# A change to a kernel

A Trainium2 kernel in raw Bass. Each change is traced through the code before it is run; then its result is given, and at the end why.

## The inputs

From the reference program:

~~~python
kernel_name = 'mk_dlrm_tower_d1_rec_r8_ea4f64'
~~~

The reference program's inputs, by name, type and shape:

~~~text
dense_ctx: float32 [1024, 16]
ids: int32 [1024, 32]
tbl_0: float32 [1000, 16]
tbl_1: float32 [12500, 16]
tbl_2: float32 [125000, 16]
tbl_3: float32 [12500, 16]
tbl_4: float32 [125000, 16]
tbl_5: float32 [1250, 16]
tbl_6: float32 [1000, 16]
tbl_7: float32 [1000, 16]
tbl_8: float32 [1250, 16]
tbl_9: float32 [125000, 16]
tbl_10: float32 [1000, 16]
tbl_11: float32 [12500, 16]
tbl_12: float32 [125000, 16]
tbl_13: float32 [125000, 16]
tbl_14: float32 [1000, 16]
tbl_15: float32 [1250, 16]
tbl_16: float32 [125000, 16]
tbl_17: float32 [12500, 16]
tbl_18: float32 [125000, 16]
tbl_19: float32 [12500, 16]
tbl_20: float32 [1000, 16]
tbl_21: float32 [12500, 16]
tbl_22: float32 [125000, 16]
tbl_23: float32 [125000, 16]
tbl_24: float32 [125000, 16]
tbl_25: float32 [1000, 16]
tbl_26: float32 [125000, 16]
tbl_27: float32 [1000, 16]
tbl_28: float32 [1250, 16]
tbl_29: float32 [1000, 16]
tbl_30: float32 [125000, 16]
tbl_31: float32 [12500, 16]
W_top1: float32 [208, 512]
b_top1: float32 [512]
W_top2: float32 [512, 256]
b_top2: float32 [256]
W_top3: float32 [256, 1]
L0_rec_W0: float32 [32, 32, 64]
L0_rec_W1: float32 [32, 64, 64]
L0_rec_W2: float32 [32, 64, 64]
~~~

## The kernel

This version passes the check below. Lines that stand in the diff are not repeated here, as marked.

~~~python
from contextlib import ExitStack
import concourse.bass as bass
from concourse import mybir
F32 = mybir.dt.float32
I32 = mybir.dt.int32
U32 = mybir.dt.uint32
ALU = mybir.AluOpType
RELU = mybir.ActivationFunctionType.Relu
SQUARE = mybir.ActivationFunctionType.Square
AX_X = mybir.AxisListType.X
B, M, D = 1024, 32, 16
K = 64
Q = 4
CHUNK = 512
PAIR = 2 * CHUNK
NP = B * D // PAIR
BP = PAIR // D
BC = CHUNK // D
# ... lines 19 to 53 stand in the diff
            return ctx.enter_context(nc.sbuf_tensor(name, shape, dt))
        def pb(name, shape):
# ... lines 56 to 67 stand in the diff
        wa_sb = sb("wa_sb", [128, ST, K])
        wb_sb = sb("wb_sb", [128, ST, K])
# ... lines 70 to 78 stand in the diff
        wt3_sb = sb("wt3_sb", [128, F2 // 128])
        state = [sb(f"state{l}", [128, CHUNK]) for l in range(3)]
# ... lines 81 to 88 stand in the diff
        wt2_sb = m_rep[:, spare + 2, :].rearrange("p (c f) -> p c f", f=F2)
        wt1a = m_rep[:, spare + 3, 0:F1]
        wt1b = m_rep[0:K + NCTX, spare + 3, F1:2 * F1]
        h1 = prod[:, 0:2, :, :].rearrange("p a b c -> p (a b) c")
        h2 = prod[:, 2, :, :]
        y_sb = prod[0:1, 3, 0, :]
        rep = [pb(f"rep{v}", [128, PAIR]) for v in range(2)]
# ... lines 96 to 102 stand in the diff
        w1_in = sem("w1_in")
        w2_in = sem("w2_in")
        top_in = sem("top_in")
        rows_ready = sem("rows_ready")
        w0_summed = sem("w0_summed")
        w0_ready = sem("w0_ready")
        diag_summed = sem("diag_summed")
# ... lines 110 to 122 stand in the diff
        xb_ready = sem("xb_ready")
        unit_ready = sem("unit_ready")
        unit_used = sem("unit_used")
        pool_ready = sem("pool_ready")
        pool_used = sem("pool_used")
        state_ready = [sem(f"state_ready{l}") for l in range(3)]
        z_ready = [sem(f"z_ready{l}") for l in range(3)]
        z_in = [sem(f"z_in{i}") for i in range(2)]
        top_ready = sem("top_ready")
        top_read = sem("top_read")
        y_ready = sem("y_ready")
        out_done = sem("out_done")
# ... lines 135 to 145 stand in the diff
            sp.dma_start(ids_sb[:, :], ids).then_inc(ids_in, 16)
# ... lines 147 to 170 stand in the diff
            for half in range(2):
                ps = slice(NP // 2 * half, NP // 2 * half + NP // 2)
                for l, dst in ((0, z01[0:K, :]), (1, z01[K:2 * K, :]), (2, z2c[0:K, :])):
                    sp.wait_ge(z_ready[l], ps.stop)
                    v = dst.rearrange("k (p a b) -> k p a b", a=2, b=BC)
                    for a in range(2):
                        sp.dma_start(v[:, ps, a, :], z_sb[l][K * a:K * a + K, ps, :]).then_inc(z_in[half], 16)
            sp.wait_ge(y_ready, Q)
            sp.dma_start(out.rearrange("b one -> one b"), y_sb).then_inc(out_done, 16)
            sp.wait_ge(out_done, 16)
        @block.gpsimd
        def _(pool):
            def gather(p, first, count):
                after(pool, x0_stored, 16 * (p - 1))
                for g in range(first, first + count):
                    pool.indirect_dma_start(
# ... lines 187 to 254 stand in the diff
                        sum_d(1, NP - 1)
                    if u == 1 and l == 1 and p > 1:
                        sum_d(2, p - 2)
                    if u == 1 and i == NS - 1:
                        sum_d(2, NP - 2)
            sum_d(2, NP - 1)
            dve.wait_ge(top_ready, 2 * (F1 + F2) // 128 + 1)
            for j in range(2, Q):
                nc.vector.tensor_copy(y_sb[:, B // Q * j:B // Q * j + B // Q],
                                      top[0][M * j:M * j + 1, 0:B // Q]).then_inc(y_ready, 1)
        @block.scalar
# ... lines 266 to 321 stand in the diff
                for mt in range(F1 // 128):
                    act.wait_ge(top_ready, g + 1)
                    nc.scalar.activation(h1[:, mt, CHUNK * half:CHUNK * half + CHUNK], top[g % 4], RELU,
                                         bias=b1_sb[:, mt:mt + 1]).then_inc(top_read, 1)
                    g += 1
            for half in range(2):
                for mt in range(F2 // 128):
                    act.wait_ge(top_ready, g + 1)
                    nc.scalar.activation(h2[:, mt, CHUNK * half:CHUNK * half + CHUNK], top[g % 4], RELU,
                                         bias=b2_sb[:, mt:mt + 1]).then_inc(top_read, 1)
                    g += 1
            act.wait_ge(top_ready, g + 1)
            for j in range(2):
                nc.scalar.copy(y_sb[:, B // Q * j:B // Q * j + B // Q],
                               top[0][M * j:M * j + 1, 0:B // Q]).then_inc(y_ready, 1)
# ... lines 337 to 463 stand in the diff
                pe.wait_ge(z_in[half], 6 * 16)
                cols = slice(CHUNK * half, CHUNK * half + CHUNK)
                for mt in range(F1 // 128):
                    f = slice(128 * mt, 128 * mt + 128)
                    after(pe, top_read, g - 3)
                    nc.tensor.matmul(top[g % 4], wt1a[:, f], z01[:, cols], start=True, stop=False)
                    nc.tensor.matmul(top[g % 4], wt1b[:, f], z2c[:, cols], start=False, stop=True).then_inc(top_ready, 1)
                    g += 1
            for half in range(2):
                cols = slice(CHUNK * half, CHUNK * half + CHUNK)
                for mt in range(F2 // 128):
                    pe.wait_ge(top_read, max(g - 3, (half + 1) * (F1 // 128)))
                    for kt in range(F1 // 128):
                        last = nc.tensor.matmul(top[g % 4], wt2_sb[:, kt, 128 * mt:128 * mt + 128], h1[:, kt, cols],
                                                start=kt == 0, stop=kt == F1 // 128 - 1)
                    last.then_inc(top_ready, 1)
                    g += 1
            pe.wait_ge(top_read, g)
            for kt in range(F2 // 128):
                for j in range(Q):
                    last = nc.tensor.matmul(top[0][M * j:M * j + 1, 0:B // Q], wt3_sb[:, kt:kt + 1],
                                            h2[:, kt, B // Q * j:B // Q * j + B // Q],
                                            start=kt == 0, stop=kt == F2 // 128 - 1)
            last.then_inc(top_ready, 1)
def kernel(**inputs):
    import numpy as np
    import concourse.bacc as bacc
    from concourse.bass_utils import run_bass_kernel_spmd
    nc = bacc.Bacc("TRN2", target_bir_lowering=False, num_devices=1)
    tbls = [np.asarray(inputs[f"tbl_{f}"]) for f in range(M)]
# ... lines 494 to 511 stand in the diff
    args = {
        "ids": ids,
# ... lines 514 to 524 stand in the diff
        "bt1": by_column(inputs["b_top1"], F1 // 128),
        "wt2": np.asarray(inputs["W_top2"]).reshape(F1 // 128, 128, F2).transpose(1, 0, 2),
        "bt2": by_column(inputs["b_top2"], F2 // 128),
        "wt3": by_column(inputs["W_top3"], F2 // 128),
        "dense": np.asarray(inputs["dense_ctx"]).T,
    }
    arrays, aps = {}, []
    for name, a in args.items():
        a = np.ascontiguousarray(a)
        arrays[f"in_{name}"] = a
        aps.append(nc.dram_tensor(f"in_{name}", a.shape, mybir.dt.from_np(a.dtype), kind="ExternalInput").ap())
    aps.append(nc.dram_tensor("out_y", (B, 1), F32, kind="ExternalOutput").ap())
    build(nc, *aps)
    r = run_bass_kernel_spmd(nc, [arrays], core_ids=[0])
    return r.results[0]["out_y"]
~~~

## The check

Each version is built for the chip and then run in the instruction-level simulator with its race detector on. The run must end, and the outputs must be finite and agree with the reference within bounds. A version can fail by a data race, a semaphore race, a deadlock, NaN or inf, wrong values, a read of memory that it has not written, or a refusal by the build. The simulator fills memory that was never written with NaN and refuses most reads of bytes that still belong to an earlier tile.

## Change 1, to the kernel above

~~~diff
--- before.py
+++ after.py
@@ -19,35 +19,32 @@
 GPP = BP // Q
 T = M // Q
 ST = 4
-EDGE = 256
+XT = 2
+QB = 2
 RING = 4
-QB = 2
+POOL_RING = 2
 M_BUFS = 3
-POOL_FROM = 3
+POOL_FROM = 2
 F1, F2 = 512, 256
 NCTX = 16
 SLOTS = [(1, 0)]
 for _p in range(1, NP):
-    SLOTS += [(1, _p)] + ([(2, _p - 1)] if _p > 0 else [])
+    SLOTS += [(1, _p), (2, _p - 1)]
 SLOTS += [(2, NP - 1)]
 NS = len(SLOTS)
 SLOT_OF = {s: i for i, s in enumerate(SLOTS)}
-def pool_in(i):
-    return i >= POOL_FROM
 def v0_units(i):
-    return 3 if pool_in(i) else 4
-def slot_units(i):
-    return v0_units(i) + 4
+    return 3 if i >= POOL_FROM else 4
 UNIT_BASE = [0]
 for _i in range(NS):
-    UNIT_BASE.append(UNIT_BASE[-1] + slot_units(_i))
-def next_layer0(i):
-    l, p = SLOTS[i]
-    return p + 1 if l == 1 and p + 1 < NP else None
-LATE = 2
-def pool_before(i):
-    return 2 * max(i - POOL_FROM, 0)
-def build(nc, ids, limits, tables, wa, wb, wd, sel, selt, rsel, w1, w2, wt1, bt1, wt2, bt2, wt3, dense, out):
+    UNIT_BASE.append(UNIT_BASE[-1] + v0_units(_i) + 4)
+POOL_SEQ = [("x", 2)]
+for _i in range(POOL_FROM, NS):
+    POOL_SEQ.append(("u", _i))
+    if SLOTS[_i][0] == 1 and SLOTS[_i][1] + 1 < NP:
+        POOL_SEQ.append(("x", SLOTS[_i][1] + 1))
+POOL_AT = {s: i for i, s in enumerate(POOL_SEQ)}
+def build(nc, ids, limits, tables, wa, wb, wd, sel, selt, w1, w2, wt1, bt1, wt2, bt2, wt3, dense, out):
     ctx = ExitStack()
     with ctx:
         def sb(name, shape, dt=F32):
@@ -56,12 +53,14 @@
             return ctx.enter_context(nc.psum_tensor(name, shape, F32))
         def sem(name):
             return ctx.enter_context(nc.semaphore(name))
-        x0_dram = nc.dram_tensor("x0_scratch", [NP, M, PAIR], F32).ap()
+        x0_dram = nc.dram_tensor("x0_scratch", [NP, 2 * M, PAIR], F32).ap()
         ids_sb = sb("ids_sb", [128, NP * GPP], I32)
         lim_sb = sb("lim_sb", [128, 2])
         rows_sb = sb("rows_sb", [128, NP * GPP], U32)
         gath = [sb(f"gath{i}", [128, GPP, D]) for i in range(2)]
         x0c = [sb(f"x0c{i}", [2 * M, CHUNK]) for i in range(2)]
+        x_rep = sb("x_rep", [128, PAIR])
+        x_rot = sb("x_rot", [128, XT, PAIR])
         xsq = sb("xsq", [2 * M, CHUNK])
         sums_sq = sb("sums_sq", [128, QB, PAIR])
         m_rep = sb("m_rep", [128, M_BUFS * T, PAIR])
@@ -70,9 +69,8 @@
         w0_sb = sb("w0_sb", [128, ST, K])
         wd_sb = sb("wd_sb", [2 * M, K])
         wdiag_sb = sb("wdiag_sb", [2 * M, K])
-        sel_sb = sb("sel_sb", [2 * M, ST, 128])
-        selt_sb = sb("selt_sb", [128, ST, 2 * M])
-        rsel_sb = sb("rsel_sb", [128, 128])
+        sel_sb = sb("sel_sb", [2 * M, QB, 128])
+        selt_sb = sb("selt_sb", [128, QB, 2 * M])
         w_sb = [None, sb("w1_sb", [128, 2, T, K]), sb("w2_sb", [128, 2, T, K])]
         b1_sb = sb("b1_sb", [128, F1 // 128])
         b2_sb = sb("b2_sb", [128, F2 // 128])
@@ -81,8 +79,7 @@
         z_sb = [sb(f"z{l}_sb", [128, NP, BC]) for l in range(3)]
         xb = [sb(f"xb{i}", [128, PAIR]) for i in range(2)]
         prod = sb("prod", [128, RING, 2, PAIR])
-        prod_pool = sb("prod_pool", [128, 2, 2, PAIR])
-        prod_edge = sb("prod_edge", [128, 2, 2, EDGE])
+        prod_pool = sb("prod_pool", [128, POOL_RING, 2, PAIR])
         spare = (NP - 3) % M_BUFS * T
         z01 = m_rep[:, spare, :]
         z2c = m_rep[0:K + NCTX, spare + 1, :]
@@ -96,7 +93,8 @@
         acc1 = pb("acc1", [128, CHUNK])
         acc2 = pb("acc2", [128, CHUNK])
         pair_sum = pb("pair_sum", [128, PAIR])
-        acc_of = [acc2, acc1, acc2]
+        acc0 = pair_sum[:, 0:CHUNK]
+        acc_of = [acc0, acc1, acc2]
         top = [rep[0][:, 0:CHUNK], rep[0][:, CHUNK:PAIR], rep[1][:, 0:CHUNK], rep[1][:, CHUNK:PAIR]]
         ids_in = sem("ids_in")
         w0_in = sem("w0_in")
@@ -110,13 +108,15 @@
         diag_ready = sem("diag_ready")
         gathered = [sem(f"gathered{i}") for i in range(2)]
         x0_stored = sem("x0_stored")
-        x_in = [sem(f"x_in{i}") for i in range(2)]
-        m_first = [sem(f"m_first{j}") for j in range(T // 2)]
-        m_in = [sem(f"m_in{i}") for i in range(M_BUFS)]
+        x0c_in = [sem(f"x0c_in{i}") for i in range(2)]
+        x_in = sem("x_in")
+        m_in = [[sem(f"m_in{i}_{j}") for j in range(T // 2)] for i in range(M_BUFS)]
         sums_ready = sem("sums_ready")
         sq_ready = sem("sq_ready")
         sq_used = sem("sq_used")
         xsq_ready = sem("xsq_ready")
+        first_x = sem("first_x")
+        first_rep = sem("first_rep")
         l0_done = sem("l0_done")
         rep0_ready = sem("rep0_ready")
         rep1_ready = sem("rep1_ready")
@@ -135,11 +135,20 @@
         def after(eng, s, count):
             if count > 0:
                 eng.wait_ge(s, count)
-        def m_tiles(p, t, n, lo=0, hi=PAIR):
+        def m_tiles(p, t, n):
             first = p % M_BUFS * T + t
-            return m_rep[:, first:first + n, lo:hi]
-        def m_loaded(p):
-            return 64 * (p // M_BUFS + (0 if p % M_BUFS == 0 else 1))
+            return m_rep[:, first:first + n, :]
+        def m_loaded(eng, p, j):
+            eng.wait_ge(m_in[p % M_BUFS][j], 16 * (p // M_BUFS + 1))
+        def x_multiplied(eng, p):
+            if p < 2:
+                eng.wait_ge(first_x, p + 1)
+            else:
+                eng.wait_ge(pool_ready, POOL_AT[("x", p)] + 1)
+        def slot_read(eng, i):
+            eng.wait_ge(unit_ready, UNIT_BASE[i + 1])
+            if i >= POOL_FROM:
+                eng.wait_ge(pool_ready, POOL_AT[("u", i)] + 1)
         block = ctx.enter_context(nc.Block())
         @block.sync
         def _(sp):
@@ -147,24 +156,30 @@
             sp.dma_start(lim_sb[:, :], limits).then_inc(ids_in, 16)
             for p in range(NP):
                 sp.wait_ge(gathered[p % 2], 16 * GPP * (p // 2 + 1))
-                flat = x0_dram[p].rearrange("m c -> (m c)").rearrange("(r c) -> r c", c=PAIR // Q)
-                sp.dma_start(flat, gath[p % 2][:, :, :].rearrange("r g d -> r (g d)")).then_inc(x0_stored, 16)
+                dst = x0_dram[p].rearrange("(again m) c -> again (m c)", again=2).rearrange("again (r c) -> r again c", c=PAIR // Q)
+                src = gath[p % 2][:, :, :].rearrange("r g d -> r (g d)")
+                sp.dma_start(dst, src[:, None, :].to_broadcast([128, 2, PAIR // Q])).then_inc(x0_stored, 16)
                 sp.wait_ge(x0_stored, 16 * (p + 1))
                 after(sp, l0_done, p - 1)
                 for a in range(2):
                     sp.dma_start(x0c[p % 2][M * a:M * a + M, :],
-                                 x0_dram[p, :, CHUNK * a:CHUNK * a + CHUNK]).then_inc(x_in[p % 2], 16)
+                                 x0_dram[p, 0:M, CHUNK * a:CHUNK * a + CHUNK]).then_inc(x0c_in[p % 2], 16)
+                if p > 0:
+                    x_multiplied(sp, p - 1)
+                rows = x0_dram[p, 0:1, :]
+                src = bass.AP(rows.tensor, rows.offset, [[0, Q], [PAIR, M], [1, PAIR]])
+                sp.dma_start(x_rep[:, :], src).then_inc(x_in, 16)
+                for t in range(XT):
+                    rows = x0_dram[p, 1 + Q * t:2 + Q * t, :]
+                    src = bass.AP(rows.tensor, rows.offset, [[PAIR, Q], [PAIR, M], [1, PAIR]])
+                    sp.dma_start(x_rot[:, t, :], src).then_inc(x_in, 16)
                 if p >= M_BUFS:
-                    last = SLOT_OF[(2, p - M_BUFS)]
-                    sp.wait_ge(unit_ready, UNIT_BASE[last + 1])
-                    after(sp, pool_ready, pool_before(last + 1))
+                    slot_read(sp, SLOT_OF[(2, p - M_BUFS)])
                 for j in range(T // 2):
                     rows = x0_dram[p, 2 * j:2 * j + 1, :]
-                    src = bass.AP(rows.tensor, rows.offset, [[0, M], [T * PAIR, Q], [1, 2 * PAIR]])
-                    sp.dma_start(m_tiles(p, 2 * j, 2), src).then_inc(m_first[j] if p == 0 else m_in[p % M_BUFS], 16)
-            last = SLOT_OF[(2, NP - 3)]
-            sp.wait_ge(unit_ready, UNIT_BASE[last + 1])
-            sp.wait_ge(pool_ready, pool_before(last + 1))
+                    src = bass.AP(rows.tensor, rows.offset, [[T * PAIR, Q], [0, M], [1, 2 * PAIR]])
+                    sp.dma_start(m_tiles(p, 2 * j, 2), src).then_inc(m_in[p % M_BUFS][j], 16)
+            slot_read(sp, SLOT_OF[(2, NP - 3)])
             for src, dst in ((wt1[0:2 * K, :], wt1a), (wt1[2 * K:3 * K + NCTX, :], wt1b), (wt2, wt2_sb), (wt3, wt3_sb[:, :]),
                              (bt1, b1_sb[:, :]), (bt2, b2_sb[:, :]), (dense, z2c[K:K + NCTX, :])):
                 sp.dma_start(dst, src).then_inc(top_in, 16)
@@ -187,68 +202,95 @@
                         out=gath[p % 2][:, g, :], out_offset=None, in_=tables,
                         in_offset=bass.IndirectOffsetOnAxis(ap=rows_sb[:, p * GPP + g:p * GPP + g + 1], axis=0),
                     ).then_inc(gathered[p % 2], 16)
-            def products(i):
+            def product(at, in0, in1):
+                if at < POOL_RING:
+                    pool.wait_ge(l0_done, at + 1)
+                else:
+                    pool.wait_ge(pool_used, at - POOL_RING + 1)
+                nc.gpsimd.tensor_tensor(prod_pool[:, at % POOL_RING], in0, in1[:, None, :].to_broadcast([128, 2, PAIR]),
+                                        ALU.mult).then_inc(pool_ready, 1)
+            def layer0_product(p):
+                pool.wait_ge(x_in, 16 * (1 + XT) * (p + 1))
+                product(POOL_AT[("x", p)], x_rot[:, :, :], x_rep)
+            def unit(i):
                 l, p = SLOTS[i]
-                par = i % 2
-                if p > 0:
-                    pool.wait_ge(m_in[p % M_BUFS], m_loaded(p))
+                m_loaded(pool, p, T // 2 - 1)
+                pool.wait_ge(xb_ready, i - POOL_FROM + 1)
+                product(POOL_AT[("u", i)], m_tiles(p, T - 2, 2), xb[i % 2])
+            pool.wait_ge(rows_ready, 1)
+            for p in range(3):
+                gather(p, 0, GPP)
+            gather(3, 0, GPP // 2)
+            layer0_product(2)
+            gather(3, GPP // 2, GPP // 2)
+            for i in range(POOL_FROM, NS):
+                l, p = SLOTS[i]
+                if l == 1:
+                    unit(i)
+                    if p + 2 < NP:
+                        gather(p + 2, 0, 4)
+                    if p + 1 < NP:
+                        layer0_product(p + 1)
+                    if p + 2 < NP:
+                        gather(p + 2, 4, 2)
                 else:
-                    for j in range(T // 2):
-                        pool.wait_ge(m_first[j], 16)
-                pool.wait_ge(xb_ready, i - POOL_FROM + 1)
-                after(pool, pool_used, i - POOL_FROM - 1)
-                nc.gpsimd.tensor_tensor(prod_edge[:, par], m_tiles(p, 4, 2, PAIR - EDGE, PAIR),
-                                        xb[par][:, None, PAIR - EDGE:PAIR].to_broadcast([128, 2, EDGE]),
-                                        ALU.mult).then_inc(pool_ready, 1)
-                nc.gpsimd.tensor_tensor(prod_pool[:, par], m_tiles(p, 6, 2),
-                                        xb[par][:, None, :].to_broadcast([128, 2, PAIR]),
-                                        ALU.mult).then_inc(pool_ready, 1)
-            pool.wait_ge(rows_ready, 1)
-            for p in range(4):
-                gather(p, 0, GPP)
-            for i in range(POOL_FROM, NS):
-                products(i)
-                p, half = 4 + (i - POOL_FROM) // 2, (i - POOL_FROM) % 2
-                if p < NP:
-                    gather(p, GPP // 2 * half, GPP // 2)
+                    more = 3 < p + 3 < NP
+                    if more:
+                        gather(p + 3, 6, 5)
+                    unit(i)
+                    if more:
+                        gather(p + 3, 11, 5)
         @block.vector
         def _(dve):
             dve.wait_ge(ids_in, 32)
             nc.vector.tensor_scalar(rows_sb[:, :], ids_sb[:, :], lim_sb[:, 0:1], lim_sb[:, 1:2],
                                     ALU.min, ALU.add).then_inc(rows_ready, 1)
-            dve.wait_ge(w0_in, 6 * 16)
-            nc.vector.tensor_tensor(wa_sb[:, :, :], wa_sb[:, :, :], wb_sb[:, :, :], ALU.add).then_inc(w0_summed, 1)
+            dve.wait_ge(w0_in, 5 * 16)
+            nc.vector.tensor_tensor(w0_sb[:, 0:XT, :], wa_sb[:, 0:XT, :], wb_sb[:, 0:XT, :], ALU.add)
+            nc.vector.tensor_tensor(wa_sb[:, XT:ST, :], wa_sb[:, XT:ST, :], wb_sb[:, XT:ST, :], ALU.add).then_inc(w0_summed, 1)
             dve.wait_ge(w0_summed, 1)
-            nc.vector.tensor_scalar(w0_sb[:, :, :], wa_sb[:, :, :], 0.5, None, ALU.mult).then_inc(w0_ready, 1)
+            nc.vector.tensor_scalar(w0_sb[:, XT:ST, :], wa_sb[:, XT:ST, :], 0.5, None, ALU.mult).then_inc(w0_ready, 1)
             dve.wait_ge(diag_summed, 1)
             nc.vector.tensor_tensor(wdiag_sb[:, :], wd_sb[:, :], acc1[0:2 * M, 0:K], ALU.subtract).then_inc(diag_ready, 1)
-            def unit(number, in0, in1, width=PAIR):
+            def first_layer0(p):
+                dve.wait_ge(x_in, 16 * (1 + XT) * (p + 1))
+                nc.vector.tensor_tensor(prod_pool[:, p], x_rot[:, :, :], x_rep[:, None, :].to_broadcast([128, XT, PAIR]),
+                                        ALU.mult).then_inc(first_x, 1)
+            def unit(number, in0, in1):
                 after(dve, unit_used, number - RING + 1)
-                nc.vector.tensor_tensor(prod[:, number % RING, :, 0:width], in0,
-                                        in1[:, None, 0:width].to_broadcast([128, 2, width]),
+                nc.vector.tensor_tensor(prod[:, number % RING], in0, in1[:, None, :].to_broadcast([128, 2, PAIR]),
                                         ALU.mult).then_inc(unit_ready, 1)
             def sum_d(l, p):
                 dve.wait_ge(state_ready[l], p + 1)
                 nc.vector.tensor_reduce(out=z_sb[l][:, p, :], in_=state[l][:, :].rearrange("k (b d) -> k b d", d=D),
                                         op=ALU.add, axis=AX_X).then_inc(z_ready[l], 1)
+            first_layer0(0)
+            dve.wait_ge(state_ready[0], 1)
+            for v in range(2):
+                for q in range(Q):
+                    last = nc.vector.tensor_copy(rep[v][M * q:M * q + M, CHUNK:PAIR], state[0][K + M * v:K + M * v + M, :])
+                last.then_inc(first_rep, 1)
             for i, (l, p) in enumerate(SLOTS):
-                base = UNIT_BASE[i]
-                if pool_in(i):
+                base, nv = UNIT_BASE[i], v0_units(i)
+                if i >= POOL_FROM:
                     dve.wait_ge(xb_ready, i - POOL_FROM + 1)
                 else:
                     dve.wait_ge(rep0_ready, i + 1)
-                if p > 0:
-                    dve.wait_ge(m_in[p % M_BUFS], m_loaded(p))
-                for u in range(v0_units(i)):
-                    if i == 0:
-                        dve.wait_ge(m_first[u], 16)
-                    width = PAIR - EDGE if pool_in(i) and u == 2 else PAIR
-                    unit(base + u, m_tiles(p, 2 * u, 2, 0, width), rep[0], width)
+                if i == 0:
+                    dve.wait_ge(first_rep, 1)
+                for u in range(nv):
+                    m_loaded(dve, p, u)
+                    unit(base + u, m_tiles(p, 2 * u, 2), rep[0])
                     if u == 1 and l == 1:
                         sum_d(0, p)
                 dve.wait_ge(rep1_ready, i + 1)
+                if i == 0:
+                    dve.wait_ge(first_rep, 2)
                 for u in range(T // 2):
-                    unit(base + v0_units(i) + u, m_tiles(p, 2 * u, 2), rep[1])
+                    m_loaded(dve, p, u)
+                    unit(base + nv + u, m_tiles(p, 2 * u, 2), rep[1])
+                    if i == 0 and u == 0:
+                        first_layer0(1)
                     if u == 0 and l == 1 and p > 0:
                         sum_d(1, p - 1)
                     if u == 0 and i == NS - 1:
@@ -266,56 +308,59 @@
         def _(act):
             for src, dst, signal in ((wa, wa_sb[:, :, :], w0_in), (wb, wb_sb[:, :, :], w0_in), (wd, wd_sb[:, :], w0_in),
                                      (selt, selt_sb[:, :, :], w0_in), (sel, sel_sb[:, :, :], w0_in),
-                                     (rsel, rsel_sb[:, :], w0_in), (w1, w_sb[1][:, :, :, :], w1_in),
-                                     (w2, w_sb[2][:, :, :, :], w2_in)):
+                                     (w1, w_sb[1][:, :, :, :], w1_in), (w2, w_sb[2][:, :, :, :], w2_in)):
                 act.dma_start(dst, src).then_inc(signal, 16)
             def relu_state(l, p):
                 after(act, z_ready[l], p)
                 nc.scalar.activation(state[l][:, :], acc_of[l][:, :], RELU).then_inc(state_ready[l], 1)
-            def square(p, t):
-                n = ST * p + t
-                act.wait_ge(sums_ready, n + 1)
-                after(act, sq_used, n - QB + 1)
-                nc.scalar.activation(sums_sq[:, n % QB, :], pair_sum[:, :], SQUARE).then_inc(sq_ready, 1)
-            def square_x(p):
-                act.wait_ge(x_in[p % 2], 32 * (p // 2 + 1))
-                after(act, l0_done, p)
-                nc.scalar.activation(xsq[:, :], x0c[p % 2][:, :], SQUARE).then_inc(xsq_ready, 1)
+            def relu_slot(i):
+                act.wait_ge(unit_used, UNIT_BASE[i + 1])
+                if i >= POOL_FROM:
+                    act.wait_ge(pool_used, POOL_AT[("u", i)] + 1)
+                relu_state(*SLOTS[i])
             def relu0(p):
                 act.wait_ge(l0_done, p + 1)
                 relu_state(0, p)
-            def copy_rep0(i):
-                if i >= NS or not pool_in(i):
-                    return
-                act.wait_ge(rep0_ready, i + 1)
-                after(act, pool_ready, pool_before(i - 1))
-                nc.scalar.copy(xb[i % 2][:, :], rep[0][:, :]).then_inc(xb_ready, 1)
-            square_x(0)
-            for t in range(ST):
-                square(0, t)
+            def squares(p):
+                act.wait_ge(x0c_in[p % 2], 32 * (p // 2 + 1))
+                after(act, l0_done, p)
+                nc.scalar.activation(xsq[:, :], x0c[p % 2][:, :], SQUARE).then_inc(xsq_ready, 1)
+                for t in range(QB):
+                    act.wait_ge(sums_ready, QB * p + t + 1)
+                    after(act, sq_used, p)
+                    nc.scalar.activation(sums_sq[:, t, :], pair_sum[:, :], SQUARE).then_inc(sq_ready, 1)
+            def replicate(i, v, chunks=2):
+                l, p = SLOTS[i]
+                act.wait_ge(state_ready[l - 1], p + 1)
+                for a in range(chunks):
+                    for q in range(Q):
+                        last = nc.scalar.copy(rep[v][M * q:M * q + M, CHUNK * a:CHUNK * a + CHUNK],
+                                              state[l - 1][K * a + M * v:K * a + M * v + M, :])
+                last.then_inc(rep1_ready if v else rep0_ready, 1)
+            squares(0)
             relu0(0)
+            replicate(0, 0, 1)
+            replicate(0, 1, 1)
             for i, (l, p) in enumerate(SLOTS):
                 if i > 0:
-                    act.wait_ge(unit_used, UNIT_BASE[i])
-                    relu_state(*SLOTS[i - 1])
-                if 0 < i <= LATE:
-                    late = next_layer0(i - 1)
-                    square_x(late)
-                    for t in range(ST):
-                        square(late, t)
-                    relu0(late)
-                nxt = next_layer0(i) if i >= LATE else None
-                if nxt is not None:
-                    square_x(nxt)
-                    square(nxt, 0)
-                    square(nxt, 1)
-                copy_rep0(i + 1)
-                if nxt is not None:
-                    square(nxt, 2)
-                    square(nxt, 3)
-                    relu0(nxt)
-            act.wait_ge(unit_used, UNIT_BASE[NS])
-            relu_state(2, NP - 1)
+                    act.wait_ge(unit_ready, UNIT_BASE[i])
+                    replicate(i, 1)
+                    relu_slot(i - 1)
+                if l == 1 and p + 1 < NP:
+                    squares(p + 1)
+                if i == 0:
+                    relu0(1)
+                if l == 2 and p + 2 < NP:
+                    relu0(p + 2)
+                if i + 1 < NS:
+                    act.wait_ge(unit_ready, UNIT_BASE[i] + v0_units(i))
+                    replicate(i + 1, 0)
+                    if i + 1 >= POOL_FROM:
+                        act.wait_ge(rep0_ready, i + 2)
+                        if i - 1 >= POOL_FROM:
+                            act.wait_ge(pool_ready, POOL_AT[("u", i - 1)] + 1)
+                        nc.scalar.copy(xb[(i + 1) % 2][:, :], rep[0][:, :]).then_inc(xb_ready, 1)
+            relu_slot(NS - 1)
             act.wait_ge(top_in, 7 * 16)
             g = 0
             for half in range(2):
@@ -337,127 +382,75 @@
         @block.tensor
         def _(pe):
             def pair_sums(p, t):
-                n = ST * p + t
-                pe.wait_ge(x_in[p % 2], 32 * (p // 2 + 1))
-                after(pe, sq_ready, n)
+                n = QB * p + t
+                pe.wait_ge(x0c_in[p % 2], 32 * (p // 2 + 1))
+                if t == 0:
+                    after(pe, state_ready[0], p)
+                else:
+                    pe.wait_ge(sq_ready, n)
                 for a in range(2):
                     last = nc.tensor.matmul(pair_sum[:, CHUNK * a:CHUNK * a + CHUNK], sel_sb[M * a:M * a + M, t, :],
                                             x0c[p % 2][M * a:M * a + M, :], start=True, stop=True)
                 last.then_inc(sums_ready, 1)
-            def layer0(p, t):
-                n = ST * p + t
-                if t == 0:
-                    after(pe, state_ready[0], p)
-                    after(pe, state_ready[2], p - 2)
-                pe.wait_ge(sq_ready, n + 1)
-                for a in range(2):
-                    last = nc.tensor.matmul(acc2[K * a:K * a + K, :], w0_sb[:, t, :],
-                                            sums_sq[:, n % QB, CHUNK * a:CHUNK * a + CHUNK], start=t == 0, stop=False)
+            def layer0(p):
+                pe.wait_ge(sq_ready, QB * p + QB)
+                for t in range(QB):
+                    for a in range(2):
+                        last = nc.tensor.matmul(acc0[K * a:K * a + K, :], w0_sb[:, XT + t, :],
+                                                sums_sq[:, t, CHUNK * a:CHUNK * a + CHUNK], start=t == 0, stop=False)
                 last.then_inc(sq_used, 1)
-            def layer0_diag(p):
+                x_multiplied(pe, p)
+                at = p if p < 2 else POOL_AT[("x", p)] % POOL_RING
+                for t in range(XT):
+                    for a in range(2):
+                        last = nc.tensor.matmul(acc0[K * a:K * a + K, :], w0_sb[:, t, :],
+                                                prod_pool[:, at, t, CHUNK * a:CHUNK * a + CHUNK], start=False, stop=False)
+                if p >= 2:
+                    last.then_inc(pool_used, 1)
                 pe.wait_ge(xsq_ready, p + 1)
                 for a in range(2):
-                    last = nc.tensor.matmul(acc2[K * a:K * a + K, :], wdiag_sb[M * a:M * a + M, :],
+                    last = nc.tensor.matmul(acc0[K * a:K * a + K, :], wdiag_sb[M * a:M * a + M, :],
                                             xsq[M * a:M * a + M, :], start=False, stop=True)
                 last.then_inc(l0_done, 1)
-            def replicate(i, v):
-                if i >= NS:
-                    return
-                l, p = SLOTS[i]
-                if i > 0:
-                    pe.wait_ge(unit_ready, UNIT_BASE[i - 1] + v0_units(i - 1) if v == 0 else UNIT_BASE[i])
-                pe.wait_ge(state_ready[l - 1], p + 1)
-                for a in range(2):
-                    rows = slice(K * a + M * v, K * a + M * v + M)
-                    last = nc.tensor.matmul(rep[v][:, CHUNK * a:CHUNK * a + CHUNK], rsel_sb[rows, :],
-                                            state[l - 1][rows, :], start=True, stop=True)
-                last.then_inc(rep1_ready if v else rep0_ready, 1)
-            def unit(acc, number, ws, start, stop, edge=None):
-                src = prod[:, number % RING]
+            def unit(acc, src, ws, start, stop, used):
                 for k, w in enumerate(ws):
-                    first, final = start and k == 0, stop and k == len(ws) - 1
-                    last = nc.tensor.matmul(acc[0:K, :], w, src[:, k, 0:CHUNK], start=first, stop=final)
-                    if edge is None:
-                        last = nc.tensor.matmul(acc[K:2 * K, :], w, src[:, k, CHUNK:PAIR], start=first, stop=final)
-                    else:
-                        wide = CHUNK - EDGE
-                        nc.tensor.matmul(acc[K:2 * K, 0:wide], w, src[:, k, CHUNK:PAIR - EDGE], start=first, stop=final)
-                        last = nc.tensor.matmul(acc[K:2 * K, wide:CHUNK], w, edge[:, k, :], start=first, stop=final)
-                last.then_inc(unit_used, 1)
+                    for a in range(2):
+                        last = nc.tensor.matmul(acc[K * a:K * a + K, :], w, src[:, k, CHUNK * a:CHUNK * a + CHUNK],
+                                                start=start and k == 0, stop=stop and k == 1)
+                last.then_inc(used, 1)
             pe.wait_ge(w0_ready, 1)
-            for t in range(ST):
-                last = nc.tensor.matmul(acc1[0:2 * M, 0:K], selt_sb[:, t, :], w0_sb[:, t, :], start=t == 0, stop=t == ST - 1)
+            for t in range(QB):
+                last = nc.tensor.matmul(acc1[0:2 * M, 0:K], selt_sb[:, t, :], w0_sb[:, XT + t, :], start=t == 0, stop=t == QB - 1)
             last.then_inc(diag_summed, 1)
             pair_sums(0, 0)
-            for t in range(1, ST):
-                pair_sums(0, t)
-                layer0(0, t - 1)
-            layer0(0, ST - 1)
+            pair_sums(0, 1)
             pe.wait_ge(diag_ready, 1)
-            layer0_diag(0)
-            replicate(0, 0)
-            replicate(0, 1)
+            layer0(0)
             pe.wait_ge(w1_in, 16)
             pe.wait_ge(w2_in, 16)
             for i, (l, p) in enumerate(SLOTS):
                 base, nv = UNIT_BASE[i], v0_units(i)
                 acc, w = acc_of[l], w_sb[l]
-                nxt = next_layer0(i) if i >= LATE else None
-                if l == 1:
-                    after(pe, state_ready[1], p)
-                else:
-                    pe.wait_ge(state_ready[0], min(p + 3, NP))
-                    after(pe, state_ready[2], p)
-                for u in range(nv):
-                    pe.wait_ge(unit_ready, base + u + 1)
-                    edge = None
-                    if u == nv - 1:
-                        if i > 0:
-                            replicate(i + 1, 0)
-                        if pool_in(i):
-                            pe.wait_ge(pool_ready, pool_before(i) + 1)
-                            edge = prod_edge[:, i % 2]
-                    unit(acc, base + u, [w[:, 0, 2 * u + k, :] for k in range(2)], u == 0, False, edge)
-                    if nxt is not None and u == 0:
-                        pair_sums(nxt, 0)
-                    if nxt is not None and u == 1:
-                        pair_sums(nxt, 1)
-                        layer0(nxt, 0)
-                if nxt is not None:
-                    pair_sums(nxt, 2)
-                    layer0(nxt, 1)
-                if pool_in(i):
-                    pe.wait_ge(pool_ready, pool_before(i) + 2)
-                    for k in range(2):
-                        for a in range(2):
-                            last = nc.tensor.matmul(acc[K * a:K * a + K, :], w[:, 0, 6 + k, :],
-                                                    prod_pool[:, i % 2, k, CHUNK * a:CHUNK * a + CHUNK],
-                                                    start=False, stop=False)
-                    last.then_inc(pool_used, 1)
-                for u in range(T // 2):
-                    number = base + nv + u
-                    pe.wait_ge(unit_ready, number + 1)
-                    final = u == T // 2 - 1
-                    if final and i > 0:
-                        replicate(i + 1, 1)
-                    unit(acc, number, [w[:, 1, 2 * u + k, :] for k in range(2)], False, final)
-                    if nxt is not None and u == 0:
-                        pair_sums(nxt, 3)
-                        layer0(nxt, 2)
-                    if nxt is not None and u == 1:
-                        layer0(nxt, 3)
-                        layer0_diag(nxt)
-                if i < LATE:
-                    late = next_layer0(i)
-                    pair_sums(late, 0)
-                    for t in range(1, ST):
-                        pair_sums(late, t)
-                        layer0(late, t - 1)
-                    layer0(late, ST - 1)
-                    layer0_diag(late)
-                if i == 0:
-                    replicate(1, 0)
-                    replicate(1, 1)
+                pooled = i >= POOL_FROM
+                after(pe, state_ready[l], p)
+                for n in range(nv + 4):
+                    pe.wait_ge(unit_ready, base + n + 1)
+                    v, u = (0, n) if n < nv else (1, n - nv)
+                    unit(acc, prod[:, (base + n) % RING], [w[:, v, 2 * u + k, :] for k in range(2)],
+                         n == 0, not pooled and n == nv + 3, unit_used)
+                    if l == 1 and p + 1 < NP:
+                        if n == 3:
+                            pair_sums(p + 1, 0)
+                        if n == 5:
+                            pair_sums(p + 1, 1)
+                    if i == 0 and n == 6:
+                        layer0(1)
+                    if l == 2 and p + 2 < NP and n == 0:
+                        layer0(p + 2)
+                if pooled:
+                    at = POOL_AT[("u", i)]
+                    pe.wait_ge(pool_ready, at + 1)
+                    unit(acc, prod_pool[:, at % POOL_RING], [w[:, 0, T - 2 + k, :] for k in range(2)], False, True, pool_used)
             pe.wait_ge(top_in, 7 * 16)
             g = 0
             for half in range(2):
@@ -494,18 +487,17 @@
     sizes = np.array([t.shape[0] for t in tbls])
     firsts = np.concatenate([[0], np.cumsum(sizes)[:-1]])
     w0 = np.asarray(inputs["L0_rec_W0"])
-    pm, ph = np.triu_indices(M, 1)
-    n = len(pm)
+    k, m = np.meshgrid(np.arange(1, M // 2 + 1), np.arange(M), indexing="ij")
+    pm, ph = m.ravel(), (m + k).ravel() % M
+    twice = (k.ravel() < M // 2).astype(np.float32)[:, None]
     def by_pair(a):
-        wide = np.zeros((ST * 128, K), np.float32)
-        wide[:n] = a
-        return wide.reshape(ST, 128, K).transpose(1, 0, 2)
+        return a.reshape(ST, 128, K).transpose(1, 0, 2)
     sel = np.zeros((M, ST * 128), np.float32)
-    sel[pm, np.arange(n)] = 1
-    sel[ph, np.arange(n)] = 1
-    rsel = np.repeat(np.eye(M, dtype=np.float32), Q, axis=1)
+    sel[pm, np.arange(ST * 128)] = 1
+    sel[ph, np.arange(ST * 128)] = 1
+    sel = sel.reshape(M, ST, 128)[:, XT:]
     def by_tile(w):
-        return np.asarray(w).reshape(Q, T, 2, M, K).transpose(3, 0, 2, 1, 4).reshape(128, 2, T, K)
+        return np.asarray(w).reshape(Q, T, 2, M, K).transpose(0, 3, 2, 1, 4).reshape(128, 2, T, K)
     def by_column(v, n):
         return np.asarray(v).reshape(n, 128).T
     ids = np.asarray(inputs["ids"]).reshape(NP, Q, GPP, M).transpose(3, 1, 0, 2).reshape(128, -1)
@@ -514,11 +506,10 @@
         "limits": np.repeat(np.stack([sizes - 1, firsts], 1).astype(np.float32), Q, axis=0),
         "tables": np.concatenate(tbls, axis=0),
         "wa": by_pair(w0[pm, ph]),
-        "wb": by_pair(w0[ph, pm]),
+        "wb": by_pair(np.where(twice, w0[ph, pm], np.zeros_like(w0[ph, pm]))),
         "wd": np.tile(w0[np.arange(M), np.arange(M)], (2, 1)),
-        "sel": np.tile(sel.reshape(M, ST, 128), (2, 1, 1)),
-        "selt": np.tile(sel.reshape(M, ST, 128).transpose(2, 1, 0), (1, 1, 2)),
-        "rsel": np.tile(rsel, (Q, 1)),
+        "sel": np.tile(sel, (2, 1, 1)),
+        "selt": np.tile(sel.transpose(2, 1, 0), (1, 1, 2)),
         "w1": by_tile(inputs["L0_rec_W1"]),
         "w2": by_tile(inputs["L0_rec_W2"]),
         "wt1": np.asarray(inputs["W_top1"]),
~~~

### Trace

1. Hunks in order.
- Constants: `XT = 2`, `POOL_RING = 2`, `POOL_FROM = 2`, `POOL_SEQ`, `POOL_AT`; `EDGE`, `LATE` go.
- Buffers: `x0_dram` doubles in rows; `x_rep`, `x_rot` are new; `sel_sb`, `selt_sb` shrink; `rsel_sb`, `prod_edge` go.
- PSUM: `acc0 = pair_sum[:, 0:CHUNK]`.
- Semaphores: `x0c_in`, one `x_in`, `m_in[i][j]`, `first_x`, `first_rep`.
- SP: doubled store, rotated loads, new tile order.
- Pool: layer-0 products and `unit` share `prod_pool`.
- DVE: `first_layer0`, first replication.
- ACT: replication into `rep` by copies.
- PE: new `layer0`, no replication.
- Host: pairs by rotation, `by_tile` order q, m.

2. Does SBUF still hold it? Bytes per partition: ids 1024, lim 8, rows 1024, gath 2048, x0c 4096, x_rep 4096, x_rot 8192, xsq 2048, sums_sq 8192, m_rep 98304 bring 129032. The wa/wb/w0 tiles add 3072, wd/wdiag 512, sel 1024, selt 512, w1/w2 8192, b1/b2/wt3 32, giving 142376. State 6144, z 6144, xb 8192, prod 32768, prod_pool 16384 give 212008. The Trainium skill, under "SBUF — State Buffer", gives about 208 KiB usable, 212992 bytes. About 984 remain; padding of four small tensors to 32 bytes costs 88. It fits narrowly, with builder constants not shown. PSUM is rep 4 banks, acc1, acc2, pair_sum 2: eight, as before.

3. Do the rotated reads stay inside written rows? The largest row is `1 + Q * t + q + m` = 1+4+3+31 = 39, below 64. The store writes both copies: `again r c -> r again c` is [128,2,256], matching the broadcast source. Partition 4m+q goes to flat offset 256(4m+q), row m. SP waits `x0_stored, 16 * (p + 1)` before reading. Closed.

4. Is the layer-0 algebra right? Index (k-1)*32+m gives tile t, partition 32q+m with k = 1+4t+q, exactly what `x_rot` and `x_rep` hold. Tiles 0 and 1 use wa+wb on products. Tiles 2 and 3 use half the sum on squared sums, and the diagonal subtracts only these through `selt_sb` and `w0_sb[:, XT + t, :]`. At k=16 each pair occurs twice, but `twice` zeroes wb, so w[m,m+16] and w[m+16,m] each count once. Correct.

5. Layers 1 and 2: tiles are loaded by `[[T * PAIR, Q], [0, M], [1, 2 * PAIR]]`, so partition 32q+m holds row 8q+t. `rep[v]` at 32q+m holds state row `K * a + M * v + m`. `transpose(0, 3, 2, 1, 4)` puts weights at 32q+m. Agreed.

6. Does `acc0` in pair_sum's first bank clash? `pair_sums(p, 0)` waits `state_ready[0]` >= p, so relu0(p-1) has read it. `pair_sums(p, 1)` waits sq_ready 2p+1. `layer0(p)` waits sq_ready 2p+2, so both squares have finished. `start=t == 0` clears each half's own quadrants, and the group is issued unbroken. ACT overwrites `sums_sq` only after `sq_used` >= p. No clash.

7. First trip. DVE does `first_layer0(0)` at x_in 48; PE's layer0(0) reads prod_pool[0] after first_x 1 and raises l0_done. relu0(0) raises state_ready[0]. ACT writes columns 0:512 of each rep, DVE 512:1024, which are different banks. The first units wait rep0_ready 1 and first_rep 1; v=1 waits rep1_ready 1 and first_rep 2. In slot 0, unit 4 precedes `first_layer0(1)`, needing x_in 96; SP needs only first_x 1. PE reaches n=6, then layer0(1) at first_x 2. ACT's squares(1) run on PE n=3 and n=5, then relu0(1) waits l0_done 2. No cycle; relu0(1) also waits z_ready[0] 1, which DVE raises after its copies from state[0].

8. Does Pool's order equal `POOL_SEQ` and PE's consumption? Sequence: x2, u2, u3, x3, u4, u5, x4. Pool issues layer0_product(2), unit(2), unit(3), layer0_product(3), unit(4). PE does layer0(2) at slot 2 n=0, u2, u3, layer0(3) at slot 4 n=0, u4. They agree, through x15 produced in slot 27 and read in slot 28. Buffer 0 waits l0_done 1, buffer 1 l0_done 2; at=2 waits pool_used 1. Gathers for p=4 are 4+2+5+5 = 16; for p=15 they complete in slot (2,12), where `3 < p + 3 < NP` still holds.

9. Could Pool lock against SP? x3 needs x_in 192. SP at p=3 needs the second half of gather 3, issued after x2, plus l0_done 2 and pool_ready 1. In the middle, x(p+1) in slot 2p-1 needs l0_done p, from slot 2p-4, and SP's earlier `slot_read` of slot (2,p-3), also 2p-4. All lie in the past. Next loads of `x_rep` wait for the multiplying engine, so a count of 48(p+1) cannot be met by a later load. Per-j `m_in` increments likewise wait for the old tile's last reader.

10. Is `rep` overwritten under a reader? replicate(i+1,0) waits `UNIT_BASE[i] + v0_units(i)`; replicate(i,1) waits `UNIT_BASE[i]`. For pooled slots DVE reads rep[0] only after xb_ready, so ACT's copy out cannot overlap in that bank. xb is rewritten after pool_ready for slot i-1, and DVE never reads it.

11. Single `state[1]`: replicate(2,0) runs at the end of ACT's i=1, replicate(2,1) at the start of i=2, then `relu_slot(1)` overwrites. The value is right. No semaphore separates that read from the write, but both are on ACT, which the Trainium skill, under "PSUM — Partial Sum Buffer", calls strict FIFO. This is a write after a read, not a read after a write. DVE's reader is covered by `z_ready[l]`. State[0] is replaced at slot (2,p), after slot (1,p+1) replicated it.

12. Is ACT's order a deadlock? At i=2: replicate(2,1), relu_slot(1), relu0(2), which needs PE n=0 of slot 2 and pool x2. DVE already has xb_ready 1 from i=1. relu_slot(2) at i=3 waits pool_used 2; Pool has xb_ready 1 for u2. DVE's sum_d(2,0) in slot 3 follows replicate(3,1), already issued. Last trip: replicate(31,0) needs state_ready[1] 16, raised by relu_slot(29) at i=30; slot 31 waits state_ready[2] 15 from relu_slot(30) at i=31. Ends.

13. Operands: copies of 32 partitions start at 0, 32, 64 or 96; PSUM outputs are fp32; Pool touches SBUF only; DVE takes at most one PSUM tensor. `w0_in` counts five DMAs. In the tail PE writes `top` only after every unit has been consumed.

14. No fault is met. The riskiest new access is the ACT write of `rep[0]` beside DVE's reads, closed by `act.wait_ge(unit_ready, UNIT_BASE[i] + v0_units(i))`. The residual doubts are the 984 bytes of SBUF and the same-engine overwrite of `state[1]`. The forecast is a pass.

Verdict before the run: it passes the check (chance of passing: 80 in 100).

### Result

The version failed with a data race.

~~~text
RaceCondition: Single-core race (core 0)
WRITE(state1) without proper synchronization with prior op READ(state1) which is Activation instruction #56, but this WRITE is only synchronized with Activation instructions through #51.
Prior Instruction I-2265 : ACT TensorCopy out=[dt.float32@rep1_set+98304:[[1024, 32], [1, 512]]] in=[dt.float32@state1_set+16384:[[512, 32], [1, 512]]] 
Current Instruction I-2272 : ACT Activation wait:S[z_ready1]>=1 out=[dt.float32@state1_set:[[512, 128], [1, 512]]] in=[dt.float32@acc1_set:[[512, 128], [1, 512]], 0, 1, 0] func=ActivationFunctionType.Relu  update:S[state_ready1]++1
~~~

## Trying a fix

Step 11 names the pair but wrongly trusts ACT's queue: `replicate(2, 1)` reads `state1` (#56, I-2265), then `relu_slot(1)` writes it (I-2272). Sync through #51 comes from `rep0_ready` 3; `z_ready1` 1 adds nothing. Wait on `rep1_ready` before every `relu_slot(i - 1)`, covering all later overwrites of `state[1]`.

~~~diff
--- before.py
+++ after.py
@@ -346,4 +346,5 @@
                     act.wait_ge(unit_ready, UNIT_BASE[i])
                     replicate(i, 1)
+                    act.wait_ge(rep1_ready, i + 1)
                     relu_slot(i - 1)
                 if l == 1 and p + 1 < NP:
~~~

The last copy of `replicate(i, 1)` raises `rep1_ready` to i + 1, so the wait covers all eight copies before the overwrite. It cannot deadlock, since ACT issued those copies just before. `state[0]` is already ordered through DVE units and `unit_used` or `l0_done`. No buffer is added. What remains is a fault in later slots or in the values that this early stop hid; a pass is likely. Chance of passing: 86 in 100.

The patched version passed the check.

The run confirms that the wait cures the race in the simulator; the patched version was not run on a chip. It orders more than the fault needs: 15 of its 31 waits guard an overwrite of `state[1]`. Of the other 16, 15 precede writes of `state[2]`, which no replication reads, and the one at `i == 1` precedes the first write of `state[1]`. What it gives up is ACT's freedom to start those before the copies complete. By the code, a wait restricted to `l == 2 and i < NS - 1` would do; that form was not run.

## Why change 1 failed

By the run's report, issue order on ACT does not order a later activation's write after an earlier copy's read of the same bytes. Before the change PE read the state, and ACT's `unit_used` wait followed `replicate(i + 1, 1)`. The Trainium skill, under "ScalarE: Activation LUTs", says back-to-back ACTIVATEs overlap by about 93 ns; that settles no write after read, so harm on a chip is unclear.

The trace in hindsight. Step 11 went wrong. It found the exact pair and wrote "No semaphore separates that read from the write, but both are on ACT". It then closed the pair on strict FIFO and on its being a write after a read. FIFO speaks of queue order; that the earlier copies had finished reading was assumed. Step 14's "No fault is met" rests on that closure and falls with it.

The printed code showed the gap. ACT waits for its own earlier copy with `act.wait_ge(rep0_ready, i + 2)` before the `xb` copy, while nothing on ACT waited on `rep1_ready`. Step 10 checked overwrites and reads of `rep` and `xb`, correctly, but did not ask what that missing wait left open for the copies' source.

The clause on `state[0]` in step 11 reaches a sound result without giving the chain. `relu0` waits for `l0_done`, which PE raises after units that DVE computed behind `rep1_ready`. No such chain exists for `state[1]`. Step 2's 212008 bytes and step 8's sequence recount correctly.

To carry over. When one engine both reads a buffer and later overwrites the same bytes, look for a semaphore path from the read's completion to that write, direct or through another engine. Strict FIFO on ACT did not satisfy the race detector here.
